# A change to a kernel

A Trainium2 kernel in raw Bass. Each change is traced through the code before it is run; then its result is given, and at the end why.

## The inputs

From the reference program:

~~~python
kernel_name = 'mk_conv_preact_d2_conv_nhwc384_e450c2'
_drawn_inputs = setup_inputs
def setup_inputs(seed: int = 0):
    np.random.seed(seed)
    _w = jnp.asarray
    def _rec_inputs():
        import jax
        import jax.numpy as jnp
        _gk = jax.random.key(seed)
        x = 0.0001064 + 1 * jax.random.normal(jax.random.fold_in(_gk, 1), (2, 256, 256, 384), jnp.float32)
        return x
    x = _rec_inputs()
    def _L0_conv_setup():
        import jax, jax.numpy as jnp
        import numpy as np
        WINDOW = (1, 5, 20)
        FILL = 1.0
        def box_sum(x, axis, w):
            if w == 1:
                return x
            lo = w // 2
            hi = w - lo - 1
            xm = jnp.moveaxis(x, axis, -1)
            shp = xm.shape
            xr = xm.reshape(-1, 1, shp[-1])
            k = jnp.ones((1, 1, w), x.dtype)
            y = jax.lax.conv_general_dilated(xr, k, window_strides=(1,), padding=[(lo, hi)])
            return jnp.moveaxis(y.reshape(shp), -1, axis)
        key = jax.random.key(seed)
        x = jax.random.normal(key, (2, 256, 256, 384), dtype=jnp.float32)
        return {'x': x}
    _L0_conv_all = _L0_conv_setup()
    _L0_conv_in = {k: v for k, v in _L0_conv_all.items() if k in ()}
    del _L0_conv_all
    def _L1_conv_setup():
        import jax, jax.numpy as jnp
        import numpy as np
        WINDOW = (1, 5, 20)
        FILL = 1.0
        def box_sum(x, axis, w):
            if w == 1:
                return x
            lo = w // 2
            hi = w - lo - 1
            xm = jnp.moveaxis(x, axis, -1)
            shp = xm.shape
            xr = xm.reshape(-1, 1, shp[-1])
            k = jnp.ones((1, 1, w), x.dtype)
            y = jax.lax.conv_general_dilated(xr, k, window_strides=(1,), padding=[(lo, hi)])
            return jnp.moveaxis(y.reshape(shp), -1, axis)
        key = jax.random.key(seed)
        x = jax.random.normal(key, (2, 256, 256, 384), dtype=jnp.float32)
        return {'x': x}
    _L1_conv_all = _L1_conv_setup()
    _L1_conv_in = {k: v for k, v in _L1_conv_all.items() if k in ()}
    del _L1_conv_all
    return {
        "x": x,
    }
def setup_inputs(seed=0):
    import zlib
    import numpy as np
    out = dict(_drawn_inputs(seed))
    spreads = {}
    factors = {}
    for name, (base, spread) in spreads.items():
        noise = np.random.default_rng([zlib.crc32(name.encode()), seed]).standard_normal(out[name].shape)
        drawn = base * np.exp(spread * noise) if base else spread * noise
        out[name] = jnp.asarray(drawn.astype(out[name].dtype))
    for name, factor in factors.items():
        out[name] = (out[name] * factor).astype(out[name].dtype)
    return out
~~~

## The kernel

This version passes the check below. Parts that the changes do not touch are left out, as marked.

~~~python
from contextlib import ExitStack
import concourse.bass as bass
from concourse import mybir
from concourse.alu_op_type import AluOpType as ALU
F32 = mybir.dt.float32
ACT = mybir.ActivationFunctionType
P = 128
GROUPS = 32
EPS = 1e-5
W_BOX = 5
C_BOX = 20
C_LO = C_BOX // 2
C_HI = C_BOX - C_LO - 1
TILE_ROWS = 8
PAIRS = TILE_ROWS // 2
BODY = 2 * PAIRS
TINY = 2.0 ** -100
LN_SCALE = 2.0 ** 38
VAR_SCALE = 2.0 ** -40
LN2 = 0.6931471805599453
LN_TABLES = "natural_log_exp_and_others"
def similarity_layers_kernel(nc, x, out):
    B, H, W, C = x.shape
    HALVES = W // P
    KB = C // P
    CG = C // GROUPS
    SEGS = TILE_ROWS * HALVES
    PSEG = 2 * HALVES
    UNITS = 2 * KB
    TILES = H // TILE_ROWS
    NPAIR = H // 2
    LAYERS = 2
    PHASES = [(layer, b) for layer in range(LAYERS) for b in range(B)]
    NP_ = len(PHASES)
    assert W == 2 * P and C == 3 * P and TILES % 4 == 0 and B == 2 and TILES >= 8
    SPLIT = TILES // 2
    CUT = GROUPS // 2
    MID = SPLIT // 2
    UPFRONT = 2
    BESIDE = TILES - UPFRONT
    BESIDE_SPLIT = (SPLIT - UPFRONT) // 2
    BESIDE_END = BESIDE // 2
    REACH = W_BOX // 2
    WN = P + REACH
    HALF_COL = [0, P - REACH]
    c_span = [(max(0, P * k - C_HI), min(C, P * (k + 1) + C_LO)) for k in range(KB)]
    def tiles_of(t, b):
        return t[b].rearrange("h (j p) c -> p (h j) c", p=P)
    x1 = nc.dram_tensor("first_layer_out", x.shape, F32, kind="Internal").ap()
    source = [x, x1]
    target = [x1, out]
    with ExitStack() as ctx:
        def sb(name, shape, dt=F32):
            return ctx.enter_context(nc.sbuf_tensor(name, shape, dt))
        def sem(name):
            return ctx.enter_context(nc.semaphore(name))
# ... lines 57 to 59 left out
        y_out = [y_both[:, i * SEGS:(i + 1) * SEGS, :] for i in range(2)]
        stat_tiles = [x_in[0], x_in[1], y_out[0], y_out[1]]
        stat_pairs = [x_both, y_both]
        centred = [sb(f"centred{i}", [P, PSEG, C]) for i in range(2)]
        square = [sb(f"square{i}", [P, PSEG, C]) for i in range(2)]
        sT = [sb(f"sT{i}", [P, KB, 2 * W]) for i in range(2)]
        tT = [sb(f"tT{i}", [P, KB, 2 * W]) for i in range(2)]
        recip = [sb(f"recip{i}", [P, PSEG, C]) for i in range(2)]
        newton = sb("newton", [P, PSEG, C])
        beside = sb("beside", [P, SEGS, C])
        out_stats = sb("out_stats", [P, GROUPS, SPLIT * 6])
        beside_stats = sb("beside_stats", [P, GROUPS, SPLIT * 6])
        lane_mv = [sb(f"lane_mv{b}", [P, 2, GROUPS, 2]) for b in range(B)]
        stat_tmp = sb("stat_tmp", [P, 5, GROUPS])
# ... lines 74 to 76 left out
        rstd_col = [sb(f"rstd_col{i}", [P, KB]) for i in range(NP_)]
# ... lines 78 to 82 left out
        over_p = sb("over_p", [P, P])
        bias_ln = sb("bias_ln", [P, 1])
        bias_exp = sb("bias_exp", [P, 1])
        bias_var = sb("bias_var", [P, 1])
        bias_rstd = sb("bias_rstd", [P, 1])
        width_ps = [ctx.enter_context(nc.psum_tensor(f"width_ps{i}", [P, 2 * W], F32)) for i in range(3)]
        den_ps = [ctx.enter_context(nc.psum_tensor(f"den_ps{i}", [P, 512], F32)) for i in range(3)]
        num_ps = [ctx.enter_context(nc.psum_tensor(f"num_ps{i}", [P, 512], F32)) for i in range(2)]
        in_landed = [sem(f"in_landed{i}") for i in range(4)]
        out_landed = [sem(f"out_landed{i}") for i in range(2)]
        ones_set = sem("ones_set")
# ... lines 94 to 100 left out
        rows_centred = sem("rows_centred")
        rows_squared = sem("rows_squared")
        width_done = sem("width_done")
        width_taken = sem("width_taken")
        den_done = sem("den_done")
        num_done = sem("num_done")
        log_done = sem("log_done")
        recip_done = sem("recip_done")
        den_used = sem("den_used")
        num_used = sem("num_used")
        ratio_done = sem("ratio_done")
        rows_out = sem("rows_out")
        stats_done = sem("stats_done")
        dve_chain = sem("dve_chain")
        means_asked = sem("means_asked")
        means_given = sem("means_given")
        log_asked = sem("log_asked")
        log_given = sem("log_given")
        mean_ready = sem("mean_ready")
        params_ready = sem("params_ready")
        def pairs_before(ph):
            return ph * NPAIR
        def in_phase(ph, p):
            return (ph + 1, p - NPAIR) if isinstance(p, int) and p >= NPAIR else (ph, p)
        def is_opening(ph, p, n):
            return ph == 0 and isinstance(p, int) and p < n
        def looped(eng, n, body, peeled, cuts=()):
            calls = {at: call for at, call in cuts}
            starts = sorted({0, n} | set(calls) | {p for p in peeled} | {p + 1 for p in peeled if p + 1 < n})
            for lo, hi in zip(starts, starts[1:]):
                if calls.get(lo) is not None:
                    calls[lo]()
                if lo in peeled:
                    body(lo, lo)
                elif hi > lo:
                    with eng.Fori(lo, hi) as i:
                        body(i, lo)
        def finish_pair(ph):
            return BESIDE_END * BODY if ph == 0 else BODY
        chunk = GROUPS // PAIRS
        with nc.Block() as block:
# ... lines 142 to 206 left out
            def loads_before(ph):
                return TILES // 4 + ph * (TILES // 2)
            @block.gpsimd
            def _(pool):
# ... lines 211 to 236 left out
                def centre(ph, p, i, e):
# ... lines 238 to 242 left out
                    if not (ph == 0 and isinstance(p, int) and p < 2):
                        pool.wait_ge(width_done, (ph * NPAIR + p - 1) * UNITS)
                    nc.gpsimd.tensor_tensor(centred[e % 2][:], x_in[slot][:, g * PSEG:(g + 1) * PSEG, :],
                                            mean_row[ph % 2][:].unsqueeze(1).to_broadcast([P, PSEG, C]),
                                            ALU.subtract).then_inc(rows_centred, 1)
                def add_ratio(ph, p, i, e):
                    slot, g = e // PAIRS, e % PAIRS
                    pool.wait_ge(ratio_done, ph * NPAIR + p + 1)
                    nc.gpsimd.tensor_tensor(y_out[slot][:, g * PSEG:(g + 1) * PSEG, :],
                                            x_in[slot][:, g * PSEG:(g + 1) * PSEG, :],
                                            y_out[slot][:, g * PSEG:(g + 1) * PSEG, :],
                                            ALU.subtract).then_inc(rows_out, 1)
                centre(0, 0, 0, 0)
                pool.wait_ge(params_ready, 1)
                centre(0, 1, 0, 1)
                for ph in range(NP_):
# ... lines 259 to 276 left out
            def _(act):
                act.preload_act_table_set(LN_TABLES)
                act.wait_ge(constants_ready, 1)
                def finish_logs(ph):
                    n = ph + 1
                    act.wait_ge(log_asked, n)
                    nc.scalar.activation(stat_tmp[:, 3, :], stat_tmp[:, 2, :], ACT.Ln, bias=bias_var[:],
                                         scale=VAR_SCALE).then_inc(log_given, 1)
                    act.wait_ge(log_given, 2 * n - 1)
                    nc.scalar.activation(stat_tmp[:, 4, :], stat_tmp[:, 3, :], ACT.Exp, bias=bias_rstd[:],
                                         scale=-0.5).then_inc(log_given, 1)
                def squares(ph, p, par, half):
                    if half == 0:
                        act.wait_ge(rows_centred, ph * NPAIR + p + 1)
                        if not is_opening(ph, p, 2):
                            act.wait_ge(width_done, (ph * NPAIR + p - 1) * UNITS)
                    h = slice(half * 2, half * 2 + 2)
                    nc.scalar.activation(square[par][:, h, :], centred[par][:, h, :], ACT.Square
                                         ).then_inc(rows_squared, 1)
                def take(ph, p, par, k, is_t):
                    u = 2 * k + is_t
                    if u == 0:
                        if isinstance(p, int) and p == 0:
                            act.wait_ge(params_ready, ph + 1)
                        if not is_opening(ph, p, 2):
                            act.wait_ge(num_done, (ph * NPAIR + p - 1) * PSEG)
                    act.wait_ge(width_done, (ph * NPAIR + p) * UNITS + u + 1)
                    src = width_ps[u % 3][:]
                    if is_t:
                        nc.scalar.activation(tT[par][:, k, :], src, ACT.Copy, scale=rvar_col[ph][:, k:k + 1]
                                             ).then_inc(width_taken, 1)
                    else:
                        nc.scalar.activation(sT[par][:, k, :], src, ACT.Square, scale=rstd_col[ph][:, k:k + 1]
                                             ).then_inc(width_taken, 1)
                def invert(ph, p, par, i):
                    base = ph * NPAIR
                    if i == 0 and not is_opening(ph, p, 2):
                        act.wait_ge(ratio_done, base + p - 1)
                    act.wait_ge(den_done, (base + p) * PSEG + i + 1)
                    nc.scalar.activation(recip[par][:, i, :], den_ps[i % 3][:, 0:C], ACT.Ln, bias=bias_ln[:],
                                         scale=LN_SCALE).then_inc(log_done, 1)
                    act.wait_ge(log_done, (base + p) * PSEG + i + 1)
                    nc.scalar.activation(recip[par][:, i, :], recip[par][:, i, :], ACT.Exp, bias=bias_exp[:],
                                         scale=-1.0).then_inc(recip_done, 1)
                def step(ph, p, par):
                    (ph1, p1), (ph2, p2) = in_phase(ph, p + 1), in_phase(ph, p + 2)
                    for what in ("S0", "L0", "T0", "L1", "S1", "Q0", "T1", "L2", "Q1", "S2", "T2", "L3"):
                        n = int(what[1])
                        if what[0] == "L":
                            invert(ph, p, par, n)
                        elif what[0] == "Q":
                            if ph2 < NP_:
                                squares(ph2, p2, par, n)
                        elif ph1 < NP_:
                            take(ph1, p1, 1 - par, n, int(what[0] == "T"))
                finish_logs(0)
                for half in range(2):
                    squares(0, 0, 0, half)
                for k in range(KB):
                    take(0, 0, 0, k, 0)
                    take(0, 0, 0, k, 1)
                    if k < 2:
                        squares(0, 1, 1, k)
                for ph in range(NP_):
                    def pairs(i, lo):
                        step(ph, i * 2, 0)
                        step(ph, i * 2 + 1, 1)
                    looped(act, NPAIR // 2, pairs, [0, NPAIR // 2 - 1],
                           [(finish_pair(ph) // 2, lambda: finish_logs(ph + 1))] if ph + 1 < NP_ else [])
            @block.tensor
            def _(pe):
                pe.wait_ge(bands_ready, 1)
                pe.wait_ge(constants_ready, 1)
                def finish_part(ph, part):
                    pe.wait_ge(means_asked, 3 * ph + part)
                    if part < 3:
                        for half in range(2):
                            last = nc.tensor.matmul(num_ps[part - 1][:, 0:GROUPS], over_p[:],
                                                    stat_two[:, 2 * (part - 1), half, :],
                                                    start=(half == 0), stop=(half == 1))
                    else:
                        for k in range(KB):
                            last = nc.tensor.transpose(den_ps[2][:, P * k:P * (k + 1)],
                                                       rstd_row[:, P * k:P * (k + 1)], identity[:])
                    last.then_inc(means_given, 1)
                def width_unit(ph, p, par, k, is_t):
                    u = 2 * k + is_t
                    if u == 0:
                        pe.wait_ge(rows_centred, ph * NPAIR + p + 1)
                    if u == 1:
                        pe.wait_ge(rows_squared, (ph * NPAIR + p + 1) * 2)
                    if not (is_opening(ph, p, 1) and u < 3):
                        pe.wait_ge(width_taken, (ph * NPAIR + p) * UNITS + u - 2)
                    data = square[par] if is_t else centred[par]
                    band = band_wc if is_t else band_w
                    bank = width_ps[u % 3]
                    for r in range(2):
                        for j in range(HALVES):
                            at = r * W + HALF_COL[j]
                            last = nc.tensor.matmul(bank[:, at:at + WN], data[:, r * 2 + j, P * k:P * (k + 1)],
                                                    band[:, j, :], start=(r == 0 and j == 0),
                                                    stop=(r == 1 and j == 1), skip_group_check=True)
                    last.then_inc(width_done, 1)
                def channel_unit(ph, p, par, i, is_num):
                    seg = (ph * NPAIR + p) * PSEG + i
                    if i == 0 and not is_num:
                        pe.wait_ge(width_taken, (ph * NPAIR + p + 1) * UNITS)
                    if is_num:
                        bank, data = num_ps[i % 2], sT[par]
                        if not (is_opening(ph, p, 1) and i < 2):
                            pe.wait_ge(num_used, seg - 1)
                    else:
                        bank, data = den_ps[i % 3], tT[par]
                        if not (is_opening(ph, p, 1) and i < 3):
                            pe.wait_ge(den_used, seg if i == 0 else seg - 2 if i == 3 else seg - 3)
                    at = (i // 2) * W + (i % 2) * P
                    for k in range(KB):
                        lo, hi = c_span[k]
                        last = nc.tensor.matmul(bank[:, lo:hi], data[:, k, at:at + P], band_c[k][:],
                                                start=(k == 0), stop=(k == KB - 1), skip_group_check=True)
                    last.then_inc(num_done if is_num else den_done, 1)
                def step(ph, p, par):
                    ph1, p1 = in_phase(ph, p + 1)
                    finishing = ph + 1 < NP_ and isinstance(p, int) and p == finish_pair(ph)
                    for what in ("S0", "F1", "D0", "F2", "T0", "D1", "S1", "F3", "N0", "T1", "D2", "S2", "N1", "T2",
                                 "D3", "N2", "N3"):
                        n = int(what[1])
                        if what[0] == "F":
                            if finishing:
                                finish_part(ph + 1, n)
                        elif what[0] in "DN":
                            if what == "D2" and finishing:
                                pe.wait_ge(params_ready, ph + 2)
                            channel_unit(ph, p, par, n, what[0] == "N")
                        elif ph1 < NP_:
                            width_unit(ph1, p1, 1 - par, n, int(what[0] == "T"))
                for part in (1, 2):
                    finish_part(0, part)
                for k in range(KB):
                    width_unit(0, 0, 0, k, 0)
                    if k == 0:
                        finish_part(0, 3)
                    width_unit(0, 0, 0, k, 1)
                pe.wait_ge(params_ready, 1)
                for ph in range(NP_):
                    def pairs(i, lo):
                        step(ph, i * 2, 0)
                        step(ph, i * 2 + 1, 1)
# ... lines 425 to 427 left out
            def _(dve):
                links = [0]
                def link(instruction):
                    links[0] += 1
                    instruction.then_inc(dve_chain, 1)
                    dve.wait_ge(dve_chain, links[0])
# ... lines 434 to 444 left out
                def measure(tile, groups, stats, column):
                    for g in groups:
                        last = nc.vector.bn_stats(stats[:, g, bass.ds(column * 6, 6)],
                                                  tile[:, :, CG * g:CG * (g + 1)])
                    return last
                def lane_totals(b, half, groups, stats):
                    for g in groups:
                        last = nc.vector.bn_aggr(lane_mv[b][:, half, g, :], stats[:, g, :])
                    link(last)
# ... lines 454 to 477 left out
                for d in range(REACH):
                    for j, col in ((0, d), (1, WN - 1 - d)):
                        last = nc.vector.tensor_scalar(band_wc[:, j, col:col + 1], band_w[:, j, col:col + 1],
                                                       float(REACH + 1 + d), None, ALU.mult)
                last.then_inc(bands_ready, 1)
                def ask_means(ph):
                    nc.vector.tensor_copy(stat_two[:, 0, :, :], lane_mv[PHASES[ph][1]][:, :, :, 0]
                                          ).then_inc(means_asked, 1)
                def finish(ph):
                    b = PHASES[ph][1]
                    asked, logs = 3 * ph, ph + 1
                    mean_l, var_l = lane_mv[b][:, :, :, 0], lane_mv[b][:, :, :, 1]
                    dve.wait_ge(means_given, asked + 1)
                    mean = num_ps[0][:, 0:GROUPS]
                    link(nc.vector.tensor_tensor(stat_two[:, 1, :, :], mean_l,
                                                 mean.unsqueeze(1).to_broadcast([P, 2, GROUPS]), ALU.subtract))
                    link(nc.vector.tensor_tensor(stat_two[:, 1, :, :], stat_two[:, 1, :, :], stat_two[:, 1, :, :],
                                                 ALU.mult))
                    nc.vector.tensor_tensor(stat_two[:, 2, :, :], stat_two[:, 1, :, :], var_l, ALU.add
                                            ).then_inc(means_asked, 1)
                    nc.vector.tensor_copy(mean_row[ph % 2][:].rearrange("p (g c) -> p g c", c=CG),
                                          mean.unsqueeze(2).to_broadcast([P, GROUPS, CG])
                                          ).then_inc(mean_ready, 1)
                    dve.wait_ge(means_given, asked + 2)
                    nc.vector.tensor_copy(stat_tmp[:, 2, :], num_ps[1][:, 0:GROUPS]).then_inc(log_asked, 1)
                    dve.wait_ge(log_asked, logs)
                    link(nc.vector.tensor_scalar(stat_tmp[:, 0, :], stat_tmp[:, 2, :], EPS, None, ALU.add))
                    dve.wait_ge(log_given, 2 * logs)
                    link(nc.vector.tensor_tensor(stat_tmp[:, 1, :], stat_tmp[:, 4, :], stat_tmp[:, 4, :], ALU.mult))
                    link(nc.vector.tensor_tensor(stat_tmp[:, 1, :], stat_tmp[:, 1, :], stat_tmp[:, 0, :], ALU.mult))
                    link(nc.vector.tensor_scalar(stat_tmp[:, 1, :], stat_tmp[:, 1, :], -0.5, 1.5, ALU.mult, ALU.add))
                    link(nc.vector.tensor_tensor(stat_tmp[:, 1, :], stat_tmp[:, 1, :], stat_tmp[:, 4, :], ALU.mult))
                    nc.vector.tensor_copy(rstd_row[:].rearrange("p (g c) -> p g c", c=CG),
                                          stat_tmp[:, 1, :].unsqueeze(2).to_broadcast([P, GROUPS, CG])
                                          ).then_inc(means_asked, 1)
                    dve.wait_ge(means_given, asked + 3)
                    link(nc.vector.tensor_copy(rstd_col[ph][:], den_ps[2][:, 0:C].rearrange(
                        "p (k n) -> p k n", n=P)[:, :, 0]))
                    nc.vector.tensor_tensor(rvar_col[ph][:], rstd_col[ph][:], rstd_col[ph][:], ALU.mult
                                            ).then_inc(params_ready, 1)
                    dve.wait_ge(params_ready, ph + 1)
                def approach(ph, p, par, i):
                    dve.wait_ge(recip_done, (ph * NPAIR + p) * PSEG + i + 1)
                    if i == 0 and not is_opening(ph, p, 1):
                        dve.wait_ge(ratio_done, ph * NPAIR + p)
                    nc.vector.scalar_tensor_tensor(newton[:, i, :], den_ps[i % 3][:, 0:C], TINY,
                                                   recip[par][:, i, :], ALU.add, ALU.mult).then_inc(den_used, 1)
                def weigh(ph, p, par, i):
                    dve.wait_ge(num_done, (ph * NPAIR + p) * PSEG + i + 1)
                    nc.vector.scalar_tensor_tensor(recip[par][:, i, :], num_ps[i % 2][:, 0:C], TINY,
                                                   recip[par][:, i, :], ALU.add, ALU.mult).then_inc(num_used, 1)
                def divide(ph, i, p, e):
                    slot, g = e // PAIRS, e % PAIRS
                    dve.wait_ge(num_used, (ph * NPAIR + p + 1) * PSEG)
                    dve.wait_ge(den_used, (ph * NPAIR + p + 1) * PSEG)
                    if g == 0 and not is_opening(ph, p, BODY):
                        dve.wait_ge(out_landed[slot], (ph * (TILES // 2) + i) * 16)
                    nc.vector.scalar_tensor_tensor(y_out[slot][:, g * PSEG:(g + 1) * PSEG, :], newton[:], 2.0,
                                                   recip[e % 2][:], ALU.subtract, ALU.mult).then_inc(ratio_done, 1)
                def measure_output(ph, i, lo, e):
                    q, early = e % PAIRS, e < PAIRS
                    quarter = range(q * chunk, (q + 1) * chunk)
                    layer, b = PHASES[ph]
                    if ph == 0 and lo == 0 and early:
                        if q == 0:
                            return
                        if q == 1:
                            dve.wait_ge(in_landed[3], (TILES // 4 + 1) * 16)
                        last = measure(y_out[1], range((q - 1) * chunk, GROUPS if q == 3 else q * chunk),
                                       beside_stats, 1)
                        if q == 3:
                            link(last)
                        return
                    if lo == 0 and early:
                        if ph > B:
                            return
                        tile, column, ends = ph * TILES - 1, TILES - SPLIT - 1, (PHASES[ph - 1][1], 1)
                    elif layer > 0:
                        return
                    else:
                        m = i * 2 + (-1 if early else 0)
                        tile = ph * TILES + m
                        column = m - SPLIT if lo > MID or (lo == MID and not early) else m
                        ends = (b, 0) if lo == MID and early else None
                    if q == 0:
                        dve.wait_ge(rows_out, (tile + 1) * PAIRS)
                    measure(y_out[1 if early else 0], quarter, out_stats, column).then_inc(stats_done, 1)
                    if ends:
                        dve.wait_ge(stats_done, tile * PAIRS + q + 1)
                        lane_totals(*ends, quarter, out_stats)
                def measure_beside(ph, i, lo, e, part):
                    q = e % PAIRS
                    if ph > 0 or lo >= BESIDE_END:
                        return
                    n = i * 2 + e // PAIRS
                    third = [range(GROUPS * t // 3, GROUPS * (t + 1) // 3) for t in range(3)]
                    if part == 0:
                        if lo == BESIDE_SPLIT and e < PAIRS and q < 3:
                            if q == 0:
                                dve.wait_ge(beside_done, n * 3)
                            lane_totals(1, 0, third[q], beside_stats)
                        if lo == BESIDE_END - 1 and e >= PAIRS and q > 0:
                            dve.wait_ge(beside_done, n * 3 + q)
                            lane_totals(1, 1, third[q - 1], beside_stats)
                    if q == 3:
                        return
                    if q == 0 and part == 0:
                        dve.wait_ge(beside_landed, (n + 1) * 16)
                    column = n + UPFRONT - (SPLIT if lo >= BESIDE_SPLIT else 0)
                    last = measure(beside, third[q][3 * part:3 * part + 3] if part < 2 else third[q][6:],
                                   beside_stats, column)
                    if part == 2:
                        last.then_inc(beside_done, 1)
# ... lines 591 to 593 left out
                measure(y_out[0], range(GROUPS), beside_stats, 0).then_inc(tile_measured, 1)
                dve.wait_ge(tile_measured, TILES // 2)
                for ph in range(NP_):
                    def tiles(i, lo):
                        for e in range(BODY):
                            p, par = i * BODY + e, e % 2
                            approach(ph, p, par, 0)
                            approach(ph, p, par, 1)
                            weigh(ph, p, par, 0)
                            measure_beside(ph, i, lo, e, 0)
                            approach(ph, p, par, 2)
                            weigh(ph, p, par, 1)
                            measure_beside(ph, i, lo, e, 1)
                            approach(ph, p, par, 3)
                            weigh(ph, p, par, 2)
                            measure_beside(ph, i, lo, e, 2)
                            finishing = (ph + 1 < NP_ and e == BODY - 1 and lo == finish_pair(ph) // BODY - 1)
                            if finishing:
                                ask_means(ph + 1)
                            weigh(ph, p, par, 3)
                            if finishing:
                                finish(ph + 1)
                            divide(ph, i, p, e)
                            measure_output(ph, i, lo, e)
                    peeled = [0] + [MID] * (PHASES[ph][0] == 0) + [BESIDE_SPLIT, BESIDE_END - 1] * (ph == 0)
                    looped(dve, NPAIR // BODY, tiles, peeled)
def kernel(x):
    import numpy as np
    import concourse.bacc as bacc
    from concourse.bass_utils import run_bass_kernel_spmd
    nc = bacc.Bacc("TRN2", target_bir_lowering=False, num_devices=1, dynamic_dma_scratch_size=1024)
    a = np.ascontiguousarray(x)
    xin = nc.dram_tensor("in_x_dram", a.shape, mybir.dt.from_np(a.dtype), kind="ExternalInput").ap()
    out = nc.dram_tensor("out_0_dram", a.shape, mybir.dt.from_np(a.dtype), kind="ExternalOutput").ap()
    similarity_layers_kernel(nc, xin, out)
    r = run_bass_kernel_spmd(nc, [{"in_x_dram": a}], core_ids=[0])
    return r.results[0]["out_0_dram"]
~~~

## The check

Each version is built for the chip and then run in the instruction-level simulator with its race detector on. The run must end, and the outputs must be finite and agree with the reference within bounds. A version can fail by a data race, a semaphore race, a deadlock, NaN or inf, wrong values, a read of memory that it has not written, or a refusal by the build. The simulator fills memory that was never written with NaN and refuses most reads of bytes that still belong to an earlier tile.

## Change 1, to the kernel above

~~~diff
--- before.py
+++ after.py
@@ -65,7 +65,6 @@
         sT = [sb(f"sT{i}", [P, KB, 2 * W]) for i in range(2)]
         tT = [sb(f"tT{i}", [P, KB, 2 * W]) for i in range(2)]
         recip = [sb(f"recip{i}", [P, PSEG, C]) for i in range(2)]
-        newton = sb("newton", [P, PSEG, C])
         beside = sb("beside", [P, SEGS, C])
         out_stats = sb("out_stats", [P, GROUPS, SPLIT * 6])
         beside_stats = sb("beside_stats", [P, GROUPS, SPLIT * 6])
@@ -85,9 +84,12 @@
         bias_exp = sb("bias_exp", [P, 1])
         bias_var = sb("bias_var", [P, 1])
         bias_rstd = sb("bias_rstd", [P, 1])
-        width_ps = [ctx.enter_context(nc.psum_tensor(f"width_ps{i}", [P, 2 * W], F32)) for i in range(3)]
-        den_ps = [ctx.enter_context(nc.psum_tensor(f"den_ps{i}", [P, 512], F32)) for i in range(3)]
-        num_ps = [ctx.enter_context(nc.psum_tensor(f"num_ps{i}", [P, 512], F32)) for i in range(2)]
+        width_ps = [ctx.enter_context(nc.psum_tensor(f"width_ps{i}", [P, 2 * W], F32)) for i in range(2)]
+        den_ps = [ctx.enter_context(nc.psum_tensor(f"den_ps{i}", [P, 2, 512], F32)) for i in range(2)]
+        num_ps = ctx.enter_context(nc.psum_tensor("num_ps", [P, 2, 512], F32))
+        mean_ps = den_ps[1][:, 0, 0:GROUPS]
+        var_ps = den_ps[1][:, 1, C:C + GROUPS]
+        root_ps = den_ps[1][:, 1, 0:C]
         in_landed = [sem(f"in_landed{i}") for i in range(4)]
         out_landed = [sem(f"out_landed{i}") for i in range(2)]
         ones_set = sem("ones_set")
@@ -108,7 +110,7 @@
         recip_done = sem("recip_done")
         den_used = sem("den_used")
         num_used = sem("num_used")
-        ratio_done = sem("ratio_done")
+        near_done = sem("near_done")
         rows_out = sem("rows_out")
         stats_done = sem("stats_done")
         dve_chain = sem("dve_chain")
@@ -247,7 +249,7 @@
                                             ALU.subtract).then_inc(rows_centred, 1)
                 def add_ratio(ph, p, i, e):
                     slot, g = e // PAIRS, e % PAIRS
-                    pool.wait_ge(ratio_done, ph * NPAIR + p + 1)
+                    pool.wait_ge(num_used, (ph * NPAIR + p + 1) * 2)
                     nc.gpsimd.tensor_tensor(y_out[slot][:, g * PSEG:(g + 1) * PSEG, :],
                                             x_in[slot][:, g * PSEG:(g + 1) * PSEG, :],
                                             y_out[slot][:, g * PSEG:(g + 1) * PSEG, :],
@@ -285,64 +287,64 @@
                     act.wait_ge(log_given, 2 * n - 1)
                     nc.scalar.activation(stat_tmp[:, 4, :], stat_tmp[:, 3, :], ACT.Exp, bias=bias_rstd[:],
                                          scale=-0.5).then_inc(log_given, 1)
-                def squares(ph, p, par, half):
-                    if half == 0:
-                        act.wait_ge(rows_centred, ph * NPAIR + p + 1)
-                        if not is_opening(ph, p, 2):
-                            act.wait_ge(width_done, (ph * NPAIR + p - 1) * UNITS)
-                    h = slice(half * 2, half * 2 + 2)
-                    nc.scalar.activation(square[par][:, h, :], centred[par][:, h, :], ACT.Square
-                                         ).then_inc(rows_squared, 1)
+                def squares(ph, p, par):
+                    act.wait_ge(rows_centred, ph * NPAIR + p + 1)
+                    if not is_opening(ph, p, 2):
+                        act.wait_ge(width_done, (ph * NPAIR + p - 2) * UNITS + KB)
+                    nc.scalar.activation(square[par][:], centred[par][:], ACT.Square).then_inc(rows_squared, 1)
                 def take(ph, p, par, k, is_t):
-                    u = 2 * k + is_t
-                    if u == 0:
-                        if isinstance(p, int) and p == 0:
-                            act.wait_ge(params_ready, ph + 1)
-                        if not is_opening(ph, p, 2):
-                            act.wait_ge(num_done, (ph * NPAIR + p - 1) * PSEG)
+                    u = k if is_t else KB + k
+                    if is_t and k == 0 and isinstance(p, int) and p == 0:
+                        act.wait_ge(params_ready, ph + 1)
+                    if k == 0 and not is_opening(ph, p, 2):
+                        act.wait_ge(den_done if is_t else num_done, (ph * NPAIR + p - 1) * 2)
                     act.wait_ge(width_done, (ph * NPAIR + p) * UNITS + u + 1)
-                    src = width_ps[u % 3][:]
+                    src = width_ps[u % 2][:]
                     if is_t:
                         nc.scalar.activation(tT[par][:, k, :], src, ACT.Copy, scale=rvar_col[ph][:, k:k + 1]
                                              ).then_inc(width_taken, 1)
                     else:
                         nc.scalar.activation(sT[par][:, k, :], src, ACT.Square, scale=rstd_col[ph][:, k:k + 1]
                                              ).then_inc(width_taken, 1)
-                def invert(ph, p, par, i):
-                    base = ph * NPAIR
-                    if i == 0 and not is_opening(ph, p, 2):
-                        act.wait_ge(ratio_done, base + p - 1)
-                    act.wait_ge(den_done, (base + p) * PSEG + i + 1)
-                    nc.scalar.activation(recip[par][:, i, :], den_ps[i % 3][:, 0:C], ACT.Ln, bias=bias_ln[:],
+                def invert(ph, p, par, h):
+                    halves = (ph * NPAIR + p) * 2 + h + 1
+                    if not is_opening(ph, p, 2):
+                        act.wait_ge(num_used, (ph * NPAIR + p - 2) * 2 + h + 1)
+                    act.wait_ge(den_done, halves)
+                    both = recip[par][:, 2 * h:2 * h + 2, :]
+                    nc.scalar.activation(both, den_ps[h][:, :, 0:C], ACT.Ln, bias=bias_ln[:],
                                          scale=LN_SCALE).then_inc(log_done, 1)
-                    act.wait_ge(log_done, (base + p) * PSEG + i + 1)
-                    nc.scalar.activation(recip[par][:, i, :], recip[par][:, i, :], ACT.Exp, bias=bias_exp[:],
-                                         scale=-1.0).then_inc(recip_done, 1)
+                    act.wait_ge(log_done, halves)
+                    nc.scalar.activation(both, both, ACT.Exp, bias=bias_exp[:], scale=-1.0).then_inc(recip_done, 1)
                 def step(ph, p, par):
                     (ph1, p1), (ph2, p2) = in_phase(ph, p + 1), in_phase(ph, p + 2)
-                    for what in ("S0", "L0", "T0", "L1", "S1", "Q0", "T1", "L2", "Q1", "S2", "T2", "L3"):
+                    finishing = ph + 1 < NP_ and isinstance(p, int) and p == finish_pair(ph)
+                    for what in ("T0", "L0", "G0", "T1", "T2", "Q0", "S0", "L1", "S1", "S2"):
                         n = int(what[1])
                         if what[0] == "L":
                             invert(ph, p, par, n)
+                        elif what[0] == "G":
+                            if finishing:
+                                finish_logs(ph + 1)
                         elif what[0] == "Q":
                             if ph2 < NP_:
-                                squares(ph2, p2, par, n)
+                                squares(ph2, p2, par)
                         elif ph1 < NP_:
                             take(ph1, p1, 1 - par, n, int(what[0] == "T"))
                 finish_logs(0)
-                for half in range(2):
-                    squares(0, 0, 0, half)
+                squares(0, 0, 0)
                 for k in range(KB):
-                    take(0, 0, 0, k, 0)
                     take(0, 0, 0, k, 1)
-                    if k < 2:
-                        squares(0, 1, 1, k)
+                take(0, 0, 0, 0, 0)
+                squares(0, 1, 1)
+                take(0, 0, 0, 1, 0)
+                take(0, 0, 0, 2, 0)
                 for ph in range(NP_):
                     def pairs(i, lo):
                         step(ph, i * 2, 0)
                         step(ph, i * 2 + 1, 1)
-                    looped(act, NPAIR // 2, pairs, [0, NPAIR // 2 - 1],
-                           [(finish_pair(ph) // 2, lambda: finish_logs(ph + 1))] if ph + 1 < NP_ else [])
+                    looped(act, NPAIR // 2, pairs,
+                           [0, NPAIR // 2 - 1] + ([finish_pair(ph) // 2] if ph + 1 < NP_ else []))
             @block.tensor
             def _(pe):
                 pe.wait_ge(bands_ready, 1)
@@ -351,25 +353,25 @@
                     pe.wait_ge(means_asked, 3 * ph + part)
                     if part < 3:
                         for half in range(2):
-                            last = nc.tensor.matmul(num_ps[part - 1][:, 0:GROUPS], over_p[:],
+                            last = nc.tensor.matmul((mean_ps, var_ps)[part - 1], over_p[:],
                                                     stat_two[:, 2 * (part - 1), half, :],
                                                     start=(half == 0), stop=(half == 1))
                     else:
                         for k in range(KB):
-                            last = nc.tensor.transpose(den_ps[2][:, P * k:P * (k + 1)],
+                            last = nc.tensor.transpose(root_ps[:, P * k:P * (k + 1)],
                                                        rstd_row[:, P * k:P * (k + 1)], identity[:])
                     last.then_inc(means_given, 1)
                 def width_unit(ph, p, par, k, is_t):
-                    u = 2 * k + is_t
-                    if u == 0:
-                        pe.wait_ge(rows_centred, ph * NPAIR + p + 1)
-                    if u == 1:
-                        pe.wait_ge(rows_squared, (ph * NPAIR + p + 1) * 2)
-                    if not (is_opening(ph, p, 1) and u < 3):
-                        pe.wait_ge(width_taken, (ph * NPAIR + p) * UNITS + u - 2)
+                    u, pair = (k if is_t else KB + k), ph * NPAIR + p
+                    if k == 0 and is_t:
+                        pe.wait_ge(rows_squared, pair + 1)
+                    if k == 0 and not is_t:
+                        pe.wait_ge(rows_centred, pair + 1)
+                    if not (is_opening(ph, p, 1) and u < 2):
+                        pe.wait_ge(width_taken, pair * UNITS + u - 1)
                     data = square[par] if is_t else centred[par]
                     band = band_wc if is_t else band_w
-                    bank = width_ps[u % 3]
+                    bank = width_ps[u % 2]
                     for r in range(2):
                         for j in range(HALVES):
                             at = r * W + HALF_COL[j]
@@ -378,28 +380,29 @@
                                                     stop=(r == 1 and j == 1), skip_group_check=True)
                     last.then_inc(width_done, 1)
                 def channel_unit(ph, p, par, i, is_num):
-                    seg = (ph * NPAIR + p) * PSEG + i
-                    if i == 0 and not is_num:
-                        pe.wait_ge(width_taken, (ph * NPAIR + p + 1) * UNITS)
+                    pair, h = ph * NPAIR + p, i // 2
+                    if i == 0:
+                        pe.wait_ge(width_taken, pair * UNITS + (UNITS if is_num else KB))
                     if is_num:
-                        bank, data = num_ps[i % 2], sT[par]
-                        if not (is_opening(ph, p, 1) and i < 2):
-                            pe.wait_ge(num_used, seg - 1)
+                        bank, data = num_ps[:, i % 2, :], sT[par]
+                        if i % 2 == 0 and not (is_opening(ph, p, 1) and h == 0):
+                            pe.wait_ge(num_used, pair * 2 + h)
                     else:
-                        bank, data = den_ps[i % 3], tT[par]
-                        if not (is_opening(ph, p, 1) and i < 3):
-                            pe.wait_ge(den_used, seg if i == 0 else seg - 2 if i == 3 else seg - 3)
+                        bank, data = den_ps[h][:, i % 2, :], tT[par]
+                        if i % 2 == 0 and not is_opening(ph, p, 1):
+                            pe.wait_ge(den_used, pair * 2 + h - 1)
                     at = (i // 2) * W + (i % 2) * P
                     for k in range(KB):
                         lo, hi = c_span[k]
                         last = nc.tensor.matmul(bank[:, lo:hi], data[:, k, at:at + P], band_c[k][:],
                                                 start=(k == 0), stop=(k == KB - 1), skip_group_check=True)
-                    last.then_inc(num_done if is_num else den_done, 1)
+                    if i % 2 == 1:
+                        last.then_inc(num_done if is_num else den_done, 1)
                 def step(ph, p, par):
                     ph1, p1 = in_phase(ph, p + 1)
                     finishing = ph + 1 < NP_ and isinstance(p, int) and p == finish_pair(ph)
-                    for what in ("S0", "F1", "D0", "F2", "T0", "D1", "S1", "F3", "N0", "T1", "D2", "S2", "N1", "T2",
-                                 "D3", "N2", "N3"):
+                    for what in ("F1", "D0", "T0", "D1", "F2", "T1", "N0", "F3", "T2", "N1", "D2", "S0", "D3", "S1",
+                                 "N2", "S2", "N3"):
                         n = int(what[1])
                         if what[0] == "F":
                             if finishing:
@@ -412,11 +415,10 @@
                             width_unit(ph1, p1, 1 - par, n, int(what[0] == "T"))
                 for part in (1, 2):
                     finish_part(0, part)
-                for k in range(KB):
-                    width_unit(0, 0, 0, k, 0)
-                    if k == 0:
-                        finish_part(0, 3)
-                    width_unit(0, 0, 0, k, 1)
+                width_unit(0, 0, 0, 0, 1)
+                finish_part(0, 3)
+                for u in range(1, UNITS):
+                    width_unit(0, 0, 0, u % KB, int(u < KB))
                 pe.wait_ge(params_ready, 1)
                 for ph in range(NP_):
                     def pairs(i, lo):
@@ -488,7 +490,7 @@
                     asked, logs = 3 * ph, ph + 1
                     mean_l, var_l = lane_mv[b][:, :, :, 0], lane_mv[b][:, :, :, 1]
                     dve.wait_ge(means_given, asked + 1)
-                    mean = num_ps[0][:, 0:GROUPS]
+                    mean = mean_ps
                     link(nc.vector.tensor_tensor(stat_two[:, 1, :, :], mean_l,
                                                  mean.unsqueeze(1).to_broadcast([P, 2, GROUPS]), ALU.subtract))
                     link(nc.vector.tensor_tensor(stat_two[:, 1, :, :], stat_two[:, 1, :, :], stat_two[:, 1, :, :],
@@ -499,7 +501,7 @@
                                           mean.unsqueeze(2).to_broadcast([P, GROUPS, CG])
                                           ).then_inc(mean_ready, 1)
                     dve.wait_ge(means_given, asked + 2)
-                    nc.vector.tensor_copy(stat_tmp[:, 2, :], num_ps[1][:, 0:GROUPS]).then_inc(log_asked, 1)
+                    nc.vector.tensor_copy(stat_tmp[:, 2, :], var_ps).then_inc(log_asked, 1)
                     dve.wait_ge(log_asked, logs)
                     link(nc.vector.tensor_scalar(stat_tmp[:, 0, :], stat_tmp[:, 2, :], EPS, None, ALU.add))
                     dve.wait_ge(log_given, 2 * logs)
@@ -511,35 +513,37 @@
                                           stat_tmp[:, 1, :].unsqueeze(2).to_broadcast([P, GROUPS, CG])
                                           ).then_inc(means_asked, 1)
                     dve.wait_ge(means_given, asked + 3)
-                    link(nc.vector.tensor_copy(rstd_col[ph][:], den_ps[2][:, 0:C].rearrange(
+                    link(nc.vector.tensor_copy(rstd_col[ph][:], root_ps.rearrange(
                         "p (k n) -> p k n", n=P)[:, :, 0]))
                     nc.vector.tensor_tensor(rvar_col[ph][:], rstd_col[ph][:], rstd_col[ph][:], ALU.mult
                                             ).then_inc(params_ready, 1)
                     dve.wait_ge(params_ready, ph + 1)
-                def approach(ph, p, par, i):
-                    dve.wait_ge(recip_done, (ph * NPAIR + p) * PSEG + i + 1)
-                    if i == 0 and not is_opening(ph, p, 1):
-                        dve.wait_ge(ratio_done, ph * NPAIR + p)
-                    nc.vector.scalar_tensor_tensor(newton[:, i, :], den_ps[i % 3][:, 0:C], TINY,
-                                                   recip[par][:, i, :], ALU.add, ALU.mult).then_inc(den_used, 1)
-                def weigh(ph, p, par, i):
-                    dve.wait_ge(num_done, (ph * NPAIR + p) * PSEG + i + 1)
-                    nc.vector.scalar_tensor_tensor(recip[par][:, i, :], num_ps[i % 2][:, 0:C], TINY,
-                                                   recip[par][:, i, :], ALU.add, ALU.mult).then_inc(num_used, 1)
-                def divide(ph, i, p, e):
-                    slot, g = e // PAIRS, e % PAIRS
-                    dve.wait_ge(num_used, (ph * NPAIR + p + 1) * PSEG)
-                    dve.wait_ge(den_used, (ph * NPAIR + p + 1) * PSEG)
-                    if g == 0 and not is_opening(ph, p, BODY):
+                def approach(ph, p, par, h):
+                    dve.wait_ge(recip_done, (ph * NPAIR + p) * 2 + h + 1)
+                    near = den_ps[h][:, :, 0:C]
+                    nc.vector.scalar_tensor_tensor(near, near, TINY, recip[par][:, 2 * h:2 * h + 2, :],
+                                                   ALU.add, ALU.mult).then_inc(near_done, 1)
+                def correct(ph, p, par, h):
+                    dve.wait_ge(near_done, (ph * NPAIR + p) * 2 + h + 1)
+                    both = recip[par][:, 2 * h:2 * h + 2, :]
+                    nc.vector.scalar_tensor_tensor(both, den_ps[h][:, :, 0:C], 2.0, both, ALU.subtract, ALU.mult
+                                                   ).then_inc(den_used, 1)
+                def weigh(ph, p, i, e, h):
+                    slot, at = e // PAIRS, (e % PAIRS) * PSEG + 2 * h
+                    dve.wait_ge(num_done, (ph * NPAIR + p) * 2 + h + 1)
+                    dve.wait_ge(den_used, (ph * NPAIR + p) * 2 + h + 1)
+                    if h == 0 and e % PAIRS == 0 and not is_opening(ph, p, BODY):
                         dve.wait_ge(out_landed[slot], (ph * (TILES // 2) + i) * 16)
-                    nc.vector.scalar_tensor_tensor(y_out[slot][:, g * PSEG:(g + 1) * PSEG, :], newton[:], 2.0,
-                                                   recip[e % 2][:], ALU.subtract, ALU.mult).then_inc(ratio_done, 1)
-                def measure_output(ph, i, lo, e):
+                    nc.vector.scalar_tensor_tensor(y_out[slot][:, at:at + 2, :], num_ps[:, :, 0:C], TINY,
+                                                   recip[e % 2][:, 2 * h:2 * h + 2, :], ALU.add, ALU.mult
+                                                   ).then_inc(num_used, 1)
+                def measure_output(ph, i, lo, e, part):
                     q, early = e % PAIRS, e < PAIRS
                     quarter = range(q * chunk, (q + 1) * chunk)
+                    eighth = quarter[part * chunk // 2:(part + 1) * chunk // 2]
                     layer, b = PHASES[ph]
                     if ph == 0 and lo == 0 and early:
-                        if q == 0:
+                        if q == 0 or part == 0:
                             return
                         if q == 1:
                             dve.wait_ge(in_landed[3], (TILES // 4 + 1) * 16)
@@ -559,9 +563,12 @@
                         tile = ph * TILES + m
                         column = m - SPLIT if lo > MID or (lo == MID and not early) else m
                         ends = (b, 0) if lo == MID and early else None
-                    if q == 0:
+                    if q == 0 and part == 0:
                         dve.wait_ge(rows_out, (tile + 1) * PAIRS)
-                    measure(y_out[1 if early else 0], quarter, out_stats, column).then_inc(stats_done, 1)
+                    last = measure(y_out[1 if early else 0], eighth, out_stats, column)
+                    if part == 0:
+                        return
+                    last.then_inc(stats_done, 1)
                     if ends:
                         dve.wait_ge(stats_done, tile * PAIRS + q + 1)
                         lane_totals(*ends, quarter, out_stats)
@@ -597,24 +604,22 @@
                     def tiles(i, lo):
                         for e in range(BODY):
                             p, par = i * BODY + e, e % 2
+                            finishing = (ph + 1 < NP_ and e == BODY - 1 and lo == finish_pair(ph) // BODY - 1)
+                            measure_beside(ph, i, lo, e, 0)
                             approach(ph, p, par, 0)
+                            measure_beside(ph, i, lo, e, 1)
+                            correct(ph, p, par, 0)
+                            weigh(ph, p, i, e, 0)
+                            measure_beside(ph, i, lo, e, 2)
+                            measure_output(ph, i, lo, e, 0)
                             approach(ph, p, par, 1)
-                            weigh(ph, p, par, 0)
-                            measure_beside(ph, i, lo, e, 0)
-                            approach(ph, p, par, 2)
-                            weigh(ph, p, par, 1)
-                            measure_beside(ph, i, lo, e, 1)
-                            approach(ph, p, par, 3)
-                            weigh(ph, p, par, 2)
-                            measure_beside(ph, i, lo, e, 2)
-                            finishing = (ph + 1 < NP_ and e == BODY - 1 and lo == finish_pair(ph) // BODY - 1)
                             if finishing:
                                 ask_means(ph + 1)
-                            weigh(ph, p, par, 3)
+                            correct(ph, p, par, 1)
+                            weigh(ph, p, i, e, 1)
                             if finishing:
                                 finish(ph + 1)
-                            divide(ph, i, p, e)
-                            measure_output(ph, i, lo, e)
+                            measure_output(ph, i, lo, e, 1)
                     peeled = [0] + [MID] * (PHASES[ph][0] == 0) + [BESIDE_SPLIT, BESIDE_END - 1] * (ph == 0)
                     looped(dve, NPAIR // BODY, tiles, peeled)
 def kernel(x):
~~~

### Trace

1. The diff, hunk by hunk:
   - `newton` is removed from SBUF.
   - PSUM becomes `width_ps` 2 x [P,512], `den_ps` 2 x [P,2,512] and `num_ps` [P,2,512]. `mean_ps`, `var_ps` and `root_ps` are views of `den_ps[1]`.
   - `ratio_done` is replaced by `near_done`.
   - `add_ratio` waits on `num_used`.
   - ACT: `squares` works on whole pairs, `take` uses `u = k` or `KB + k`, `invert` works on halves, and `step` gains `G0`.
   - PE: `finish_part` writes the new views, `width_unit` uses `u % 2`, `channel_unit` counts halves, and the step order is new.
   - DVE `finish` reads the new views.
   - DVE `approach` works in place in PSUM, `correct` is new, and `weigh` writes `y_out`.
   - `measure_output` is split in two parts.
   - The DVE tile body is reordered, with `ask_means` between `approach(..,1)` and `correct(..,1)`.

2. PSUM space. A [P,512] fp32 tensor is 2 KiB, one bank. The total is 2 + 4 + 2 = 8 banks, exactly the eight that exist. `mean_ps` is in the first bank of `den_ps[1]`, columns 0-31. `root_ps` (0-383) and `var_ps` (384-415) are in the second. SBUF use shrinks.

3. Operand legality. `approach` reads `near` from PSUM and `recip` from SBUF, and writes fp32 to PSUM. The Trainium skill's PSUM page allows VectorE one PSUM tensor input and 4-byte writes. `correct` and `weigh` also have one PSUM input each. Each matmul still writes within one bank, since `bank` is `[:, i % 2, :]`. This closes.

4. Width units. Order per pair is T0,T1,T2,S0,S1,S2 with u = 0..5, and `u % 2` alternates banks. `pe.wait_ge(width_taken, pair * UNITS + u - 1)`: at pair 1, T0 waits 5, so pair 0's u=4 (bank 0) is taken; S2 waits 10, so pair 1's u=3 is taken. The bank is free each time. `squares` waits `(p - 2) * UNITS + KB`, which covers the three T units that read `square[par]` two pairs earlier. PE and ACT both work in this order, in the prologue as well.

5. Den banks. D0 of pair p waits `den_used >= 2p - 1`, so `correct(p-1, 0)` has finished. D2 waits `2p`, so `correct(p-1, 1)` has finished. For p = 119 these are 237 and 238. N0 waits `num_used >= 2p` and N2 waits `2p + 1`. Each follows the last reader of those banks. Ordinary trips close.

6. Recip and output. `invert` waits `num_used >= (p-2)*2 + h + 1`, the last reader of that half. `approach` waits `recip_done`, after both Ln and Exp, so its in-place write to `den_ps[h]` follows ACT's read. `correct` waits `near_done`, `weigh` waits `den_used`. `add_ratio` waits `num_used >= (p+1)*2`, both halves. These close.

7. The opening `finish_part(0, ...)` uses `den_ps[1]` before any den unit, and `pe.wait_ge(params_ready, 1)` precedes step 0. No other user of `den_ps[1]` is alive. This closes.

8. The later finishes. With TILES = 32, `BESIDE_END = (32 - 2)//2 = 15`, so `finish_pair(0) = 120`. DVE finishes at lo = 14, e = 7, p = 119. There DVE issues:
   - `approach(0, 119, 1, 1)`
   - `ask_means(1)`, which increments `means_asked` to 4
   - `correct(0, 119, 1, 1)`, which reads `den_ps[1][:, :, 0:C]`
   - `weigh(.., 1)`, then `finish(1)`.

   PE starts step 120 with `F1`: `pe.wait_ge(means_asked, 3 * ph + part)` is 3*1 + 1 = 4. It then writes `mean_ps = den_ps[1][:, 0, 0:GROUPS]`.

9. Question: does anything make F1 wait for `correct(119, 1)`? The value 4 comes from the `ask_means` copy, issued before `correct`. Other PE waits ahead of F1:
   - step 119's D2 waits `den_used >= 238` (pair 118);
   - N2 waits `num_used >= 239`, given by `weigh(119, 0)`, which precedes `approach(119, 1)`;
   - S2 of pair 120 waits `width_taken >= 724`, an ACT count;
   - N3 has no wait of its own, as `i % 2 == 1`.

   None needs `den_used` 240, the increment of `correct(119, 1)`. D2 of step 120 is the wait for 240, and it comes after F1. `correct` itself waits only `near_done >= 240`, which the preceding `approach` gives, so it does not wait on PE either.

10. So the F1 matmuls and `correct(119, 1)` are unordered on columns 0-31 of one PSUM bank. F1 first would replace the product den*recip by group means before `correct` reads it. Together, they collide in one bank and quadrant; the Trainium skill's PSUM page says TensorE writing while VectorE accesses the same bank and quadrant is a hardware error, and the chip does not arbitrate. The old kernel put the mean in `num_ps[0]`, while the DVE work left after `ask_means` was `weigh(.., 3)` on `num_ps[1]`. The move into `den_ps[1]` lost that separation. Phases 1 and 2 repeat it at p = 7 against step 8.

11. F2 and F3. F2 is asked after `correct` and `weigh` of pair 119, and writes bank two while DVE copies the mean from bank one, which is separate. F3 is asked after `var_ps` was copied. D2 of step 120 waits `params_ready` 2. These close; only F1 is early.

12. Deadlock in step 120. D0 needs `den_used` 239. D1 is before F2, so ACT's `L0` can finish and `G0` can reach `log_asked`. ACT's T0 of pair 121 needs the PE T0, issued before F2. PE's T1 waits `width_taken` 121*6 = 726, all taken in ACT's step 119. N0 waits `num_used` 240, given before `finish(1)`. F3 then gets its logs. No cycle is found.

13. `measure_output`. `chunk` is 8, so the two eighths are 4 groups each. `stats_done` rises once, in part 1, as its counts expect. Part 0 at q = 0 waits for `rows_out` of the previous tile, whose `weigh` calls are already issued. This closes.

14. Left out, among others: part of `centre`, the pool's tile loop and PE's final `looped` call. None can make F1 follow `correct(119, 1)`, since PE's printed step and `finish_part` hold the deciding waits.

15. Weighing. One fault is found: `ask_means` releases the PE write to `mean_ps` while `correct(.., 1)` still has to read the same bytes. The missing order exists on every schedule, although the physical overlap depends on timing. Data flow, space and progress otherwise hold. The forecast is a data race on `den_ps[1]` at the first finish beside running work, between pair 119's `correct` and step 120's F1.

Verdict before the run: it fails with a data race (chance of passing: 5 in 100).

### Result

The version failed with a data race.

~~~text
PsumBankConflict: PSUM bank conflict (core 0): PE WRITE(den_ps1) and the earlier DVE READ(den_ps1) both use PSUM bank 4, partitions 0-31, and nothing orders them: the earlier instruction is DVE instruction #3371 and engine PE is only synchronized with DVE instructions through #3370.
Prior Instruction I-9819 : DVE TensorScalarPtr wait:S[near_done]>=240 out=[dt.float32@recip1_set+768:[[1536, 128], [1, 768]]] in=[dt.float32@den_ps1_set:[[1024, 128], [512, 2], [1, 384]], 2, dt.float32@recip1_set+768:[[1536, 128], [1, 768]]] op0=AluOpType.subtract reverse0=False op1=AluOpType.mult reverse1=False apply_transpose=False is_tensor_scalar_addr=False is_scalar_tensor_tensor=True is_tensor_tensor_scan=False negate_second_output=False  update:S[den_used]++1
Current Instruction I-3012 :  PE Matmult wait:S[means_asked]>=4 out=[dt.float32@den_ps1_set:[[1024, 128], [1, 32]]] in=[dt.float32@stat_two_set:[[192, 128], [1, 32]], dt.float32@over_p_set:[[128, 128], [1, 128]]] start_tensor_calc=True stop_tensor_calc=False tile_size=(128, 128) tile_position=(0, 0) 
~~~

## Trying a fix

Steps 8 to 10 found it. DVE #3371 is `correct(0, 119, 1, 1)`, waiting `near_done` 240; #3370 is the `ask_means(1)` copy; the PE write is F1 on `mean_ps`. The ask must follow `correct`; moving it mends phases 1 and 2 too.

~~~diff
--- before.py
+++ after.py
@@ -614,7 +614,7 @@
                             measure_output(ph, i, lo, e, 0)
                             approach(ph, p, par, 1)
+                            correct(ph, p, par, 1)
                             if finishing:
                                 ask_means(ph + 1)
-                            correct(ph, p, par, 1)
                             weigh(ph, p, i, e, 1)
                             if finishing:
~~~

With the ask behind `correct(.., 1)`, the count 4 that F1 awaits also covers the last read of `den_ps[1]`. No count changes. `correct` needs only `near_done`, and its inputs come from D3 and L1 of step 119, so F1 at step 120 closes no cycle. F2, F3 and D2 keep their waits. The remaining risk is a second fault behind this one, perhaps in the earlier `measure_beside` or in a left-out count. Chance of passing: 86 in 100.

The patched version passed the check.

The pass confirms that no second fault lay behind the first in the simulator; the patched version was not run on a chip. The patch cures the fault: the copy that frees `F1` now stands behind `correct(.., 1)` in the DVE's queue, at all three later finishes. It adds no wait, and rests on that queue's order. It gives up the overlap of `F1` with that `correct` and keeps the rest of the change. No other place needs mending.

## Why change 1 failed

The rule comes from the message and the Trainium skill's PSUM page: two engines in one bank and quadrant must be ordered. Before change 1 the mean went to `num_ps[0]`, whose last reader `weigh(.., 2)` preceded `ask_means`; only `weigh(.., 3)` on `num_ps[1]` came after it. By that page a chip is harmed when the two overlap: an error and wrong data. An early `F1` would also overwrite columns 0-31.

The trace in hindsight. Steps 8 to 10 decided it, with the right pair, bank tensor and counts. The counts of step 9 hold when recounted: S2 of pair 120 waits pair * UNITS + u - 1 = 120*6 + 5 - 1 = 724, and N2 of pair 119 waits pair * 2 + h = 119*2 + 1 = 239. Step 14 rested on left-out lines. The patched version's pass bears out, for the simulator, what the trace concluded on deadlock, width banks and the opening. The trace named no second fault, and the run showed none.

To carry over. When a scratch result moves to another PSUM bank, list the last accesses, reads and writes, that other engines make to that bank and quadrant before the new write. Then check that the new write waits, directly or through a chain of waits and queue order, for a count that is reached only after them.
